# A change to a kernel

A Trainium2 kernel in raw Bass. Each change is traced through the code before it is run; then its result is given, and at the end why.

## The inputs

From the reference program:

~~~python
kernel_name = 'mk_hybrid_d2_jaxref_r8_2926e0'
~~~

The reference program's inputs, by name, type and shape:

~~~text
L0_attn_a_x: float32 [1, 2048, 128]
L0_attn_a_w_qkv: float32 [384, 128]
L0_attn_a_w_out: float32 [128, 128]
L0_attn_a_q_norm_w: float32 [8]
L0_attn_a_k_norm_w: float32 [8]
L0_attn_b_W_qk: float32 [128, 256]
L0_attn_b_b_qk: float32 [256]
L0_attn_b_W_v: float32 [128, 256]
L0_attn_b_b_v: float32 [256]
L0_attn_b_W_g: float32 [128, 256]
L0_attn_b_b_g: float32 [256]
L0_attn_b_W_o: float32 [256, 128]
L0_attn_b_b_o: float32 [128]
L0_ffn_Win: float32 [128, 64]
L0_ffn_bin_: float32 [64]
L0_ffn_W1: float32 [64, 16]
L0_ffn_b1: float32 [64, 16]
L0_ffn_W2: float32 [64, 16]
L0_ffn_b2: float32 [64]
L0_ffn_Wout: float32 [64, 128]
L0_ffn_bout: float32 [128]
L1_attn_a_W_qkv: float32 [384, 128]
L1_attn_a_W_out: float32 [128, 128]
L1_attn_b_time_decay: float32 [128]
L1_attn_b_time_first: float32 [128]
L1_attn_b_time_mix_k: float32 [1, 1, 128]
L1_attn_b_time_mix_v: float32 [1, 1, 128]
L1_attn_b_time_mix_r: float32 [1, 1, 128]
L1_attn_b_Wk: float32 [128, 128]
L1_attn_b_Wv: float32 [128, 128]
L1_attn_b_Wr: float32 [128, 128]
L1_attn_b_Wo: float32 [128, 128]
L1_ffn_ln1_w: float32 [128]
L1_ffn_ln1_b: float32 [128]
L1_ffn_ln2_w: float32 [128]
L1_ffn_ln2_b: float32 [128]
L1_ffn_conv_w: float32 [128, 1, 3]
L1_ffn_attn_w: float32 [128, 384]
L1_ffn_proj_w: float32 [128, 128]
L1_ffn_router_w: float32 [128, 4]
L1_ffn_expert_wv: float32 [4, 128, 1024]
L1_ffn_expert_proj: float32 [4, 512, 128]
~~~

## The kernel

This version passes the check below. Parts that the changes do not touch are left out, as marked.

~~~python
import numpy as np
import concourse.bass as bass
from concourse import mybir
from contextlib import ExitStack
F32 = mybir.dt.float32
BF16 = mybir.dt.bfloat16
ACT = mybir.ActivationFunctionType
ALU = mybir.AluOpType
AX = mybir.AxisListType
T, C, H = 2048, 128, 16
P = 128
NT = T // P
D = C // H
BANK = 512
QC = BANK // P
NQ = T // BANK
NEG = -1e30
PARTS = 3
KROWS = PARTS * PARTS * D
SHIFT = 2
# ... lines 21 to 25 left out
        self.sem, self.sent = sem, 0
    def at(self, n):
        return n + self.sent if self.sent else n
    def done(self, n):
        self.sent += n
class Kernel:
    def __init__(self, nc, ctx):
        self.nc, self.ctx, self.counters, self.count = nc, ctx, {}, 0
    def counter(self, name):
        if name not in self.counters:
            self.counters[name] = Counter(self.ctx.enter_context(self.nc.semaphore(name)))
        return self.counters[name]
    def sb(self, name, shape, dtype=F32, ctx=None):
        self.count += 1
        return (ctx or self.ctx).enter_context(self.nc.sbuf_tensor(f"{name}_{self.count}", shape, dtype))
    def ps(self, name, shape, ctx, dtype=F32):
        self.count += 1
        return ctx.enter_context(self.nc.psum_tensor(f"{name}_{self.count}", shape, dtype))
class Chain:
    def __init__(self, eng, counter):
        self.eng, self.counter, self.n = eng, counter, 0
    def __call__(self, ins):
        self.n += 1
        ins.then_inc(self.counter.sem, 1)
        self.eng.wait_ge(self.counter.sem, self.counter.at(self.n))
def bcast(ap, axis, n):
    a = ap.unsqueeze(axis)
    shape = list(a.shape)
    shape[axis] = n
    return a.broadcast_to(shape)
def load_stage(k, d, w):
    nc = k.nc
    with ExitStack() as ctx:
        maskf = k.sb("mask_f32", [P, P], F32, ctx)
        tp = k.ps("weight_t", [P, BANK], ctx)
        loaded, turned, kept = k.counter("loaded"), k.counter("weights_turned"), k.counter("weights_kept")
# ... lines 62 to 72 left out
        with nc.Block() as block:
            @block.sync
            def _(sp):
                with nc.allow_non_contiguous_dma(reason="per-channel vectors"):
                    for dst, src in plain:
                        sp.dma_start(dst, src).then_inc(loaded.sem, 16)
                sp.wait_ge(loaded.sem, loaded.at(16 * len(plain)))
            @block.tensor
            def _(pe):
                pe.wait_ge(loaded.sem, loaded.at(16 * len(plain)))
# ... lines 83 to 90 left out
            def _(dve):
                dve.wait_ge(loaded.sem, loaded.at(16 * len(plain)))
# ... lines 93 to 139 left out
        at = slice(half * M0, half * M0 + M0)
# ... lines 141 to 149 left out
def layer_norm(k, src, dst, ident, dst_t=None, affine=None, eps=1e-5):
    nc = k.nc
    with ExitStack() as ctx:
# ... lines 153 to 160 left out
        rows, turned, kept = ([k.counter(f"ln_{what}_{n}") for n in names] for what in ("rows", "turned", "kept"))
        half = NQ // 2
        with nc.Block() as block:
            @block.vector
            def _(dve):
# ... lines 166 to 176 left out
                for q in range(half):
# ... lines 178 to 180 left out
                    ins.then_inc(rows[0].sem, 1)
# ... lines 182 to 190 left out
            def _(act):
# ... lines 192 to 194 left out
                for q in range(half, NQ):
                    for i in range(QC * q, QC * q + QC):
                        ins = nc.scalar.activation(dst[:, i, :], src[:, i, :], ACT.Identity, bias=shift[:, i:i + 1], scale=rstd[:, i:i + 1])
                    ins.then_inc(rows[1].sem, 1)
# ... lines 199 to 207 left out
            def _(pe):
                if dst_t is not None:
                    for n in range(half):
                        for who in range(2):
                            q = n + who * half
                            pe.wait_ge(rows[who].sem, rows[who].at(n + 1))
# ... lines 214 to 297 left out
def project_stage(k, jobs, add_to=False):
    nc = k.nc
    with ExitStack() as ctx:
# ... lines 301 to 303 left out
        with nc.Block() as block:
            @block.tensor
            def _(pe):
                for n, ((chunks, dst, bias), i) in enumerate(units):
                    if n >= 8:
                        pe.wait_ge(kept.sem, kept.at(n - 7))
                    width = chunks[0][1].shape[-1]
# ... lines 311 to 315 left out
            def _(dve):
                for n, ((chunks, dst, bias), i) in enumerate(units):
                    width = chunks[0][1].shape[-1]
# ... lines 319 to 329 left out
def qkv_stage(k, w, jobs, qkv, parts_dram, mode, loads=()):
# ... lines 331 to 338 left out
    with ExitStack() as ctx:
        parts = k.sb("parts", [P, 2, 2, PARTS, QC, C], BF16, ctx)
# ... lines 341 to 345 left out
        loaded = k.counter("loaded")
# ... lines 347 to 365 left out
        def wait_raw(eng, c):
            eng.wait_ge(evacuated.sem, evacuated.at(NU * c + NU))
        def rotate(eng, chain, s, c, tmp):
            cos, sin = (t[:, tiles(c), :] for t in tables["qk"[s]])
# ... lines 370 to 375 left out
        def make_ready(eng, chain, s, c, tmp):
            if mode == "decay":
                xs = x_of(s, c).rearrange("p t (h d) -> p t h d", d=D)
                table = w["qdecay" if s == 0 else "kdecay"][:, tiles(c), :]
                last = eng.tensor_tensor(xs, xs, bcast(table, 3, D), ALU.mult)
            else:
                if c > 0:
                    eng.wait_ge(ready[s].sem, ready[s].at(c))
                last = rotate(eng, chain, s, c, tmp)
            if norm:
                chain(last)
            else:
                last.then_inc(ready[s].sem, 1)
        def normalise(eng, s, c):
            xs = x_of(s, c).rearrange("p t (h d) -> p t h d", d=D)
            eng.tensor_tensor(xs, xs, bcast(rms[:, c, :, s, :], 3, D), ALU.mult).then_inc(ready[s].sem, 1)
        with nc.Block() as block:
            @block.tensor
            def _(pe):
                def project(c):
                    for n in range(NU * c, NU * c + NU):
# ... lines 397 to 399 left out
                        width = chunks[0][1].shape[-1]
# ... lines 401 to 421 left out
            def copy_out(eng, copy, a, c):
                eng.wait_ge(turned[a].sem, turned[a].at(c + 1))
                copy(turned_sb[:, :, a, c * BANK:(c + 1) * BANK], tp[a][:]).then_inc(copied[a].sem, 1)
            @block.scalar
            def _(act):
                for n in range(NQ + 2):
                    c = n - 1
                    if 0 <= c < NQ:
                        for s in range(2):
# ... lines 431 to 433 left out
                            nc.scalar.copy(parts[:, c % 2, s, 0], x_of(s, c)).then_inc(rounded[0].sem, 1)
# ... lines 435 to 444 left out
                    if 0 <= c < NQ:
                        for s in range(2):
# ... lines 447 to 449 left out
                            nc.scalar.copy(parts[:, c % 2, s, 1], rest[:, c % 2, s]).then_inc(rounded[1].sem, 1)
# ... lines 451 to 456 left out
            def cut_rest(eng, ops, s, c):
                if 0 <= c < NQ:
                    eng.wait_ge(rounded[0].sem, rounded[0].at(2 * c + s + 1))
                    ops.tensor_tensor(rest[:, c % 2, s], x_of(s, c), parts[:, c % 2, s, 0], ALU.subtract).then_inc(left[s].sem, 1)
            def cut_last(eng, ops, s, c):
                if 0 <= c < NQ:
                    eng.wait_ge(rounded[1].sem, rounded[1].at(2 * c + s + 1))
                    if c >= 2:
                        eng.wait_ge(turned[2].sem, turned[2].at(c - 1))
                    ops.tensor_tensor(parts[:, c % 2, s, 2], rest[:, c % 2, s], parts[:, c % 2, s, 1], ALU.subtract).then_inc(left[s].sem, 1)
# ... lines 467 to 519 left out
            def _(sp):
                with nc.allow_non_contiguous_dma(reason="per-channel vectors"):
                    for dst, src in loads:
                        sp.dma_start(dst, src).then_inc(loaded.sem, 16)
                for c in range(NQ):
                    for a in range(PARTS):
                        sp.wait_ge(copied[a].sem, copied[a].at(c + 1))
                    cols = slice(c * BANK, (c + 1) * BANK)
                    for s in range(2):
                        sp.dma_start(parts_dram[s][:, :, cols], turned_sb[:, s, :, cols]).then_inc(stored.sem, 16)
                sp.wait_ge(stored.sem, stored.at(16 * 2 * NQ))
                if loads:
                    sp.wait_ge(loaded.sem, loaded.at(16 * len(loads)))
# ... lines 533 to 549 left out
HG = 4
NG = H // HG
GBUFS = 2
UNITS = [(g, j if g % 2 == 0 else NQ - 1 - j) for g in range(NG) for j in range(NQ)]
LOAD_STEPS = 10
def attention_plan():
    steps = [(u, kt) for u, (_, j) in enumerate(UNITS) for kt in range(QC * (j + 1))]
    first = [min(t for t, (v, _) in enumerate(steps) if v == u) for u in range(len(UNITS))]
    last = [max(t for t, (v, _) in enumerate(steps) if v == u) for u in range(len(UNITS))]
# ... lines 559 to 568 left out
    ends = [last[(g + 1) * NQ - 1] for g in range(NG)]
    free = [ends[g - GBUFS] + LOAD_STEPS if g >= GBUFS else -1 for g, _ in UNITS]
    ring, at = [], 0
    for t in range(-1, len(steps)):
        for half in range(2):
            for u in range(len(UNITS)):
                if t == last[u] + 3 and half == 1:
# ... lines 576 to 584 left out
    for u in range(len(UNITS)):
        if last[u] + 3 >= len(steps):
            ring.append((len(steps), 1, "out", u, None))
    assert at == len(stream)
    return steps, first, last, ring
LATE = 3
def attention_stage(k, w, v, parts_dram, scale, y):
    nc = k.nc
    STEPS, FIRST, LAST, RING = attention_plan()
    NU, NS = len(UNITS), len(STEPS)
    RBANKS, PSLOTS = 3, 6
    ROWS = KROWS + SHIFT
    counts = []
# ... lines 598 to 604 stand in the diff
        mx = k.sb("row_max", [P, HG * QC], F32, ctx)
        mxb = k.sb("row_max_parts", [P, 2, SHIFT * HG * QC], BF16, ctx)
        mxt = k.sb("row_max_turned", [SHIFT * HG * QC, 2, P], BF16, ctx)
        ot = k.sb("out_turned", [P, BANK], F32, ctx)
        masked = k.sb("masked_scores", [P, 2, BANK], F32, ctx)
        rden = k.sb("inv_denominator", [P, 2, QC, HG], F32, ctx)
        ring = [k.ps(f"stat{n}", [P, BANK], ctx) for n in range(RBANKS)]
# ... lines 612 to 619 stand in the diff
        scored, expd, pv_done = k.counter("scores_ready"), k.counter("probs_ready"), k.counter("pv_done")
        out_copied, cut = k.counter("pv_copied_out"), k.counter("probs_masked")
        v_cleared, v_ready, acc_cleared = k.counter("v_cleared"), k.counter("v_ready"), k.counter("acc_cleared")
        NL = PARTS * (HG + 1) * 16
        NPOOL = 5 * 16
        q_rows = parts_dram[0].rearrange("(h d) a t -> h a d t", d=D)
        k_rows = parts_dram[1].rearrange("(g h d) a t -> g (d a) h t", h=HG, d=D)
        OWN = [n for n, item in enumerate(RING) if item[2] == "max" and item[4][2] == UNITS[item[3]][1]]
        DIAG = [t for t, (u, kt) in enumerate(STEPS) if kt >= QC * UNITS[u][1]]
        def first_col(t):
            u, kt = STEPS[t]
# ... lines 631 to 645 stand in the diff
            def _(sp):
# ... lines 647 to 653 stand in the diff
                    g, j = UNITS[u]
                    sp.wait_ge(stat_used.sem, stat_used.at(at + 1))
# ... lines 656 to 668 stand in the diff
                todo += [(LAST[(g - GBUFS + 1) * NQ - 1] + 1, 0, g) for g in range(GBUFS, NG)]
                for _, is_shift, what in sorted(todo):
                    if is_shift:
                        load_shift(what)
                    else:
# ... lines 674 to 682 stand in the diff
                        tile = probs[:, (2 * t + hp) % PSLOTS, :, 0:P]
                        nc.gpsimd.affine_select(tile, tile, [[0, 2], [1, P]], ALU.is_ge, 0.0, base=0, channel_multiplier=-1).then_inc(cut.sem, 1)
            @block.scalar
            def _(act):
                load_q(act, 0, Q_ROWS[2:7], FIRST_COLS, begun)
                load_q(act, 0, Q_ROWS[2:7], OTHER_COLS, loaded[0])
                act.wait_ge(v_cleared.sem, v_cleared.at(1))
                nc.scalar.copy(v9[:, :, :, 0:D], v[:, :, 2 * C:3 * C].rearrange("p t (h d) -> p t h d", d=D)).then_inc(v_ready.sem, 1)
                def copy_out(u):
                    act.wait_ge(pv_done.sem, pv_done.at(LAST[u] + 1))
                    if u >= 1:
                        at = [n for n, item in enumerate(RING) if item[2] == "out" and item[3] == u - 1][0]
                        act.wait_ge(stat_full.sem, stat_full.at(at + 1))
                    nc.scalar.copy(ot[:], acc[:]).then_inc(out_copied.sem, 1)
                for t in range(NS):
                    for hp in range(2):
                        n = 2 * t + hp
# ... lines 700 to 702 left out
                        width = BANK - first_col(t)
                        nc.scalar.activation(probs[:, n % PSLOTS, :, 0:width], sc[hp][:, :, 0:width], ACT.Exp, scale=scale).then_inc(expd.sem, 1)
                        if hp == 0 and t - 2 in LAST:
# ... lines 706 to 708 left out
            def _(pe):
                def max_unit(n, u, h, s, c):
                    g, j = UNITS[u]
                    b, at = g % GBUFS, j * BANK + s * P
# ... lines 713 to 719 stand in the diff
                    rows = SHIFT * HG * QC
                    nc.tensor.transpose(ring[n % RBANKS][0:rows, 0:P // 2].bitcast(BF16), mxb[:, u % 2, :], w["ident16"][:]).then_inc(stat_full.sem, 1)
                def out_unit(n, u):
                    for i in range(QC):
                        last = nc.tensor.transpose(ring[n % RBANKS][:, i * P:(i + 1) * P], ot[:, i * P:(i + 1) * P], w["ident"][:])
                    last.then_inc(stat_full.sem, 1)
                def fill_ring(t, half):
                    for n, (at, which, kind, u, arg) in enumerate(RING):
                        if (at, which) != (t, half):
                            continue
                        if kind == "max" and arg == (0, 0, 0):
                            g = UNITS[u][0]
                            if u == 0:
                                pe.wait_ge(begun.sem, begun.at(NL - NPOOL))
                                pe.wait_ge(by_pool[0].sem, by_pool[0].at(NPOOL))
                            else:
# ... lines 736 to 741 stand in the diff
                            pe.wait_ge(out_copied.sem, out_copied.at(u + 1))
                        if n >= RBANKS:
                            pe.wait_ge(stat_used.sem, stat_used.at(n + 1 - RBANKS))
                        if kind == "max":
                            max_unit(n, u, *arg)
                        elif kind == "shift":
# ... lines 748 to 750 left out
                def scores(t, hp):
                    u, kt = STEPS[t]
                    g, j = UNITS[u]
                    b, f = g % GBUFS, first_col(t)
                    if hp == 0 and t == FIRST[u]:
# ... lines 756 to 762 stand in the diff
                    u, kt = STEPS[t]
                    g, j = UNITS[u]
                    f = first_col(t)
# ... lines 766 to 769 left out
                    for h in range(HG):
                        last = nc.tensor.matmul(acc[32 * h:32 * h + D + 1, f:BANK], v9[:, kt, g * HG + h, :], probs[:, (2 * t + h // 2) % PSLOTS, h % 2, 0:BANK - f],
                                                start=kt == 0, stop=kt == QC * j + QC - 1, tile_position=(0, 32 * h))
# ... lines 773 to 779 stand in the diff
                pe.wait_ge(acc_cleared.sem, acc_cleared.at(1))
                for t in range(NS):
                    pe.wait_ge(expd.sem, expd.at(2 * t + 1))
# ... lines 783 to 790 left out
                    fill_ring(t, 1)
                pv(NS - 1)
                fill_ring(NS, 1)
# ... lines 794 to 800 stand in the diff
                    dve.wait_ge(max_step.sem, max_step.at(chain.n))
                def max_unit(n, u, h, s, c):
                    j = UNITS[u][1]
                    col = h * QC + s
                    into = mpart[:, u % 2, col, c:c + 1]
                    if c == j:
                        width = (s + 1) * P
# ... lines 808 to 810 left out
                        nc.vector.tensor_tensor_reduce(masked[:, at % 2, 0:width], ring[n % RBANKS][:, 0:width], w["mask_row"][:, BANK - width:BANK], 1.0, NEG,
# ... lines 812 to 814 left out
                    if (h, s, c) == (HG - 1, QC - 1, j):
                        dve.wait_ge(stat_used.sem, stat_used.at(n + 1))
                        row_max(u)
                def row_max(u):
                    j = UNITS[u][1]
                    high, low = (mxb[:, u % 2, :].rearrange("p (h n i) -> p n h i", n=SHIFT, i=QC)[:, n] for n in range(SHIFT))
# ... lines 821 to 824 left out
                def shift_unit(n, u):
                    if u >= 2:
                        dve.wait_ge(shift_in[u % 2].sem, shift_in[u % 2].at(HG * 16 * (u // 2)))
                    rows = mxt.shape[0]
                    nc.vector.tensor_copy(mxt[:, u % 2, :], ring[n % RBANKS][0:rows, 0:P // 2].bitcast(BF16)).then_inc(stat_used.sem, 1)
                def out_unit(n, u):
                    g, j = UNITS[u]
                    o = ring[n % RBANKS][:].rearrange("p (t h x) -> p t h x", h=HG, x=32)
                    step(nc.vector.reciprocal(rden[:, u % 2], o[:, :, :, D]))
                    dst = y[:, j * QC:(j + 1) * QC, g * HG * D:(g + 1) * HG * D].rearrange("p t (h d) -> p t h d", d=D)
                    nc.vector.tensor_tensor(dst, o[:, :, :, 0:D], bcast(rden[:, u % 2], 3, D), ALU.mult).then_inc(stat_used.sem, 1)
                for n, (_, _, kind, u, arg) in enumerate(RING):
# ... lines 837 to 839 left out
                    elif kind == "shift":
# ... lines 841 to 843 left out
                counts.append(chain.n)
        begun.done(NL - NPOOL)
        for sig in by_pool:
# ... lines 847 to 854 stand in the diff
        stat_used.done(len(RING))
        max_step.done(counts[0])
        max_ready.done(NU)
# ... lines 858 to 862 left out
        for sig in (v_cleared, v_ready, acc_cleared):
            sig.done(1)
def spline_ffn_stage(k, w, xn_t, x):
    nc = k.nc
    HALF = T // 2
    with ExitStack() as ctx:
# ... lines 869 to 875 left out
        with nc.Block() as block:
            @block.tensor
            def _(pe):
                for c in range(2):
                    for half in range(2):
                        ins = nc.tensor.matmul(sp_in[half * M0:half * M0 + M0, c, :], w["Win"][:],
                                               xn_t[:, half * HALF + c * BANK:half * HALF + (c + 1) * BANK], start=True, stop=True,
                                               tile_position=(0, half * M0))
# ... lines 884 to 906 left out
            def _(pool):
                nc.gpsimd.tensor_tensor(x[:], x[:], bcast(w["bout"][:], 1, NT), ALU.add).then_inc(biased.sem, 1)
# ... lines 909 to 929 left out
        biased.done(1)
        out_used.done(NQ)
def chunk_stage(k, w, kk, v, q_t, k_t, width, keep, out, inner=True):
# ... lines 933 to 939 stand in the diff
        ks = k.sb("tile_k", [P, SLOTS, P], F32, ctx)
        vs = k.sb("tile_v", [P, SLOTS, H, 32 if inner else width], F32, ctx)
        state = k.sb("state", [P, SLOTS, VW], F32, ctx)
        o_ps = [k.ps(f"tile_out_ps{n}", [P, BANK], ctx) for n in range(2)]
# ... lines 944 to 950 stand in the diff
            st_ps = [k.ps(f"tile_scores_ps{n}", [P, BANK], ctx) for n in range(NB)]
        staged, masked, s_full = k.counter("tile_staged"), k.counter("tile_masked"), k.counter("tile_scored")
        o_ready, o_used, u_ready, u_kept = k.counter("tile_out"), k.counter("tile_out_used"), k.counter("state_grown"), k.counter("state_kept")
        spread_act, cleared = k.counter("tile_spread_act"), k.counter("tile_v_cleared")
# ... lines 955 to 957 left out
        with nc.Block() as block:
            @block.gpsimd
            def _(pool):
                def body(i, slot, first=False):
                    if not first:
                        pool.wait_ge(o_ready.sem, o_ready.at(i - (SLOTS - 1)))
                    nc.gpsimd.tensor_copy(qts[:, slot, :], q_t[:, bass.ds(i * P, P)]).then_inc(staged.sem, 1)
                    if inner:
                        nc.gpsimd.tensor_copy(kts[:, slot, :], k_t[:, bass.ds(i * P, P)]).then_inc(staged.sem, 1)
                        pool.wait_ge(staged.sem, staged.at(i * NS + 1))
                        nc.gpsimd.tensor_tensor(qx[:, slot, 0:HP, :], bcast(qts[:, slot, :], 1, HP), bcast(w["headmask"][:, 0:HP], 2, P), ALU.mult).then_inc(staged.sem, 1)
                    if inner:
                        nc.gpsimd.tensor_copy(ks[:, slot, :], kk[:, bass.ds(i, 1), :]).then_inc(staged.sem, 1)
                        nc.gpsimd.tensor_copy(vs[:, slot, :, 0:width], v[:, bass.ds(i, 1), :].rearrange("p o (h e) -> p (o h) e", e=width)).then_inc(staged.sem, 1)
                if inner:
                    nc.gpsimd.memset(vs[:], 0.0).then_inc(cleared.sem, 1)
                    pool.wait_ge(cleared.sem, cleared.at(1))
                for slot in range(SLOTS):
                    body(slot, slot, first=True)
                with pool.Fori(1, NT // SLOTS) as n:
                    for slot in range(SLOTS):
                        body(SLOTS * n + slot, slot)
            @block.tensor
            def _(pe):
                def scores(i, slot, first=False):
# ... lines 983 to 985 left out
                        pe.wait_ge(staged_v.sem, staged_v.at(i + 1))
                    if inner:
                        if not first:
# ... lines 989 to 996 stand in the diff
                    pe.wait_ge(masked.sem, masked.at(i * NB + NB))
                    if not first:
                        pe.wait_ge(pv_copied.sem, pv_copied.at(i))
                    for h in range(H):
                        g, j = h % QC, h // QC
                        ins = nc.tensor.matmul(pv_ps[32 * g:32 * g + 32, j * P:(j + 1) * P], vs[:, slot, h, :], sm[:, slot % 2, j, g * P:(g + 1) * P],
                                               start=True, stop=True, tile_position=(0, 32 * g))
                    ins.then_inc(pv_ready.sem, 1)
                def finish(i, slot, first_two=False):
# ... lines 1006 to 1009 left out
                    if inner:
                        pe.wait_ge(pv_copied.sem, pv_copied.at(i + 1))
                        rows = w["ident"][:].rearrange("p (g e) -> p g e", e=32)[:, :, 0:width]
                        for j in range(H // QC):
                            ins = nc.tensor.matmul(o[:, j * QC * width:(j + 1) * QC * width].rearrange("p (g e) -> p g e", e=width),
                                                   ot[:, j * P:(j + 1) * P], rows, start=False, stop=j == H // QC - 1)
                    ins.then_inc(o_ready.sem, 1)
                def body(i, slot, step=None):
                    scores(i, slot, first=step == 0)
                    if step is None or step >= 2:
                        finish(i - 2, (slot - 2) % SLOTS, first_two=step in (2, 3))
                    if inner and step != 0:
                        within(i - 1, (slot - 1) % SLOTS, first=step == 1)
                for i in range(SLOTS):
                    body(i, i, step=i)
                with pe.Fori(1, NT // SLOTS) as n:
                    for slot in range(SLOTS):
# ... lines 1027 to 1032 left out
            def _(dve):
                nc.vector.memset(state[:, 0, :], 0.0).then_inc(u_kept.sem, 1)
                def stage_k(i, slot, first=False):
                    if not first:
                        dve.wait_ge(o_ready.sem, o_ready.at(i - (SLOTS - 1)))
# ... lines 1038 to 1041 left out
                def body(i, slot, first_two=False, early=False, last=False, ahead=True):
                    par = slot % 2
                    if inner:
                        for b in range(NB):
                            dve.wait_ge(s_full.sem, s_full.at(i * NB + (b + 1)))
                            if b == 0 and not first_two:
                                dve.wait_ge(pv_ready.sem, pv_ready.at(i - 1))
                            nc.vector.tensor_tensor(sm[:, par, b, :].rearrange("p (j t) -> p j t", t=P), st_ps[b][:].rearrange("p (j t) -> p j t", t=P),
                                                    bcast(w["keep_kq"][:], 1, QC), ALU.mult).then_inc(masked.sem, 1)
                    if not last:
# ... lines 1052 to 1054 left out
                        nc.vector.tensor_tensor(state[:, (slot + 1) % SLOTS, :], u_ps[:, 0:VW], keep, ALU.mult).then_inc(u_kept.sem, 1)
                    if not inner and ahead:
                        stage_k(i + 2, (slot + 2) % SLOTS, first=first_two)
                for i in range(SLOTS):
                    body(i, i, first_two=i < 2, early=i < 3)
                with dve.Fori(1, NT // SLOTS - 1) as n:
                    for slot in range(SLOTS):
                        body(SLOTS * n + slot, slot)
                for slot in range(SLOTS):
                    body(NT - SLOTS + slot, slot, last=slot == SLOTS - 1, ahead=slot < 2)
            @block.scalar
# ... lines 1066 to 1072 stand in the diff
                    act.wait_ge(pv_ready.sem, pv_ready.at(i + 1))
                    if not first:
                        act.wait_ge(o_ready.sem, o_ready.at(i))
                    nc.scalar.copy(ot[:], pv_ps[:]).then_inc(pv_copied.sem, 1)
# ... lines 1077 to 1079 left out
                if inner:
                    for slot in range(SLOTS):
                        spread_heads(slot, slot)
                def stage_v(i, slot):
                    nc.scalar.copy(vs[:, slot, :, 0:width], v[:, bass.ds(i, 1), :].rearrange("p o (h e) -> p (o h) e", e=width)).then_inc(staged_v.sem, 1)
                if not inner:
                    for slot in range(SLOTS):
                        stage_v(slot, slot)
                def body(i, slot, first=False, more=True):
                    if inner:
                        copy_pv(i, first=first)
                        if more:
                            spread_heads(i + SLOTS, slot)
                    take_out(i, slot % 2)
                    if not inner and more:
                        stage_v(i + SLOTS, slot)
                body(0, 0, first=True)
                for slot in range(1, SLOTS):
                    body(slot, slot)
                with act.Fori(1, NT // SLOTS - 1) as n:
                    for slot in range(SLOTS):
                        body(SLOTS * n + slot, slot)
# ... lines 1102 to 1178 left out
def retention_heads_stage(k, w, v, parts_dram, part, diag, ret):
    nc = k.nc
    LONG = 2 * BANK
    ACTU = [(i, 0, min(i * P, LONG)) for i in range(5, NT)]
    DVEU = []
    for i in range(1, NT):
        at = 0 if i < 5 else LONG
# ... lines 1186 to 1188 left out
    ND = NT // QC
# ... lines 1190 to 1193 left out
    with ExitStack() as ctx:
# ... lines 1195 to 1203 left out
        loaded = [k.counter(f"ret_rows_loaded{n}") for n in range(2)]
        a_full, a_used, d_full, d_used = (k.counter("abs_" + n) for n in ("act_full", "act_used", "dve_full", "dve_used"))
        v_ready, abs_ready = k.counter("ret_v_ready"), k.counter("own_abs_ready")
        o_ready, o_used, cleared = k.counter("own_out_ready"), k.counter("own_out_used"), k.counter("abs_cleared")
# ... lines 1208 to 1216 left out
        with nc.Block() as block:
            @block.sync
            def _(sp):
                def body(h, par, first=False):
                    if not first:
                        sp.wait_ge(a_full.sem, a_full.at(h * NA - NA))
                        sp.wait_ge(d_full.sem, d_full.at(h * NV - NV))
                    for a in range(PARTS):
                        at = slice(a * PARTS * D, (a + 1) * PARTS * D)
                        sp.dma_start(qm[at, par, :], bcast(q_rows[h, a], 0, PARTS)).then_inc(loaded[par].sem, 16)
                        sp.dma_start(km[at, par, :], k_rows[h]).then_inc(loaded[par].sem, 16)
# ... lines 1228 to 1233 left out
            def _(pool):
                nc.gpsimd.memset(part[:], 0.0).then_inc(cleared.sem, 1)
                pool.wait_ge(cleared.sem, cleared.at(1))
                nc.gpsimd.memset(twice[:], 0.0).then_inc(cleared.sem, 1)
                pool.wait_ge(cleared.sem, cleared.at(2))
                nc.gpsimd.memset(twice[:, VD:VD + 1], 2.0).then_inc(cleared.sem, 1)
                pool.wait_ge(cleared.sem, cleared.at(3))
                nc.gpsimd.memset(vh[:], 0.0).then_inc(cleared.sem, 1)
                pool.wait_ge(cleared.sem, cleared.at(4))
                nc.gpsimd.memset(vh[:, :, :, VD:VD + 1], -1.0).then_inc(cleared.sem, 1)
                pool.wait_ge(cleared.sem, cleared.at(5))
# ... lines 1245 to 1257 left out
            def _(pe):
# ... lines 1259 to 1276 left out
                def body(h, turn, par, first=False, second=False):
                    pe.wait_ge(loaded[par].sem, loaded[par].at(turn * NL + NL))
                    for kind, n in order:
                        if kind == "a":
# ... lines 1281 to 1283 left out
                            i, at, width = ACTU[n]
# ... lines 1285 to 1297 left out
                        else:
                            i, at, width = DVEU[n - ND]
# ... lines 1300 to 1314 left out
            def _(act):
                act.wait_ge(cleared.sem, cleared.at(1))
# ... lines 1317 to 1335 left out
            def _(dve):
                dve.wait_ge(cleared.sem, cleared.at(1))
# ... lines 1338 to 1343 left out
                def body(h, par, first=False, first_two=False):
                    for n in range(NV):
# ... lines 1346 to 1352 left out
                        else:
                            i, at, width = DVEU[n - ND]
# ... lines 1355 to 1378 left out
def retention_norm_stage(k, w, part, diag, ret, gate, x):
    nc = k.nc
    eps = float(np.finfo(np.float32).eps)
    with ExitStack() as ctx:
# ... lines 1383 to 1387 left out
        with nc.Block() as block:
# ... lines 1389 to 1394 left out
            def _(pool):
                nc.gpsimd.tensor_tensor(gate[:], gate[:], ret[:], ALU.mult).then_inc(gated.sem, 1)
                nc.gpsimd.tensor_tensor(x[:], x[:], bcast(w["b_o"][:], 1, NT), ALU.add).then_inc(biased.sem, 1)
# ... lines 1398 to 1528 left out
        for sig in (max_ready, den_ready, num_ready, add_ready):
# ... lines 1530 to 1652 left out
def store_stage(k, x, out):
    nc = k.nc
    stored = k.counter("stored")
    with nc.Block() as block:
        @block.sync
        def _(sp):
            sp.dma_start(out.rearrange("o (t p) c -> p (o t) c", p=P), x[:]).then_inc(stored.sem, 16)
            sp.wait_ge(stored.sem, stored.at(16))
# ... lines 1661 to 1738 left out
def build(nc, d, out):
    ctx = ExitStack()
    with ctx:
        k = Kernel(nc, ctx)
# ... lines 1743 to 1749 stand in the diff
            ("w_o_r", [P, 2, C], F32), ("b_o", [P, C], F32),
            ("Win", [P, M0], F32), ("bin", [P, 1], F32), ("W1", [P, INNER], F32), ("b1", [P, INNER], F32),
            ("W2", [P, INNER], F32), ("b2", [P, 1], F32), ("Wout", [P, C], F32), ("bout", [P, C], F32),
            ("mix", [P, 3], F32), ("decay", [P, 1], F32), ("first", [P, 1], F32),
# ... lines 1754 to 1756 left out
        parts_dram = [nc.dram_tensor(f"{n}_parts", (C, PARTS, T), BF16, kind="Internal").ap() for n in "qk"]
# ... lines 1758 to 1777 left out
def shape_constants():
    t = np.arange(T, dtype=np.float32)
    freq = (1.0 / np.float32(10000.0) ** (np.arange(0, D // 2, dtype=np.float32) * np.float32(2.0) / np.float32(D))).astype(np.float32)
    ang = (t[:, None] * freq[None, :]).astype(np.float32)
    cos, sin = np.cos(ang), np.sin(ang)
    def tiles(a):
        return np.ascontiguousarray(a.reshape(NT, P, -1).transpose(1, 0, 2)).astype(np.float32)
    n = np.arange(P)
    head = np.arange(H, dtype=np.float64)
    gamma = np.log1p(-2.0 ** (-5.0 - head))
    pos = np.arange(T, dtype=np.float64)[:, None]
    decay_sum = -np.expm1(gamma * (pos + 1)) / -np.expm1(gamma)
    row = n // D
    return {
        "c_mask_qk": np.where(n[None, :] > n[:, None], NEG, 0.0).astype(np.float32),
        "c_keep_kq": (n[:, None] <= n[None, :]).astype(np.float32),
# ... lines 1794 to 1800 stand in the diff
        "c_kdecay": tiles(np.exp(gamma * (T // 2 - pos))),
    }
def kernel(**inputs):
# ... lines 1804 to 1818 left out
~~~

## The check

Each version is built for the chip and then run in the instruction-level simulator with its race detector on. The run must end, and the outputs must be finite and agree with the reference within bounds. A version can fail by a data race, a semaphore race, a deadlock, NaN or inf, wrong values, a read of memory that it has not written, or a refusal by the build. The simulator fills memory that was never written with NaN and refuses most reads of bytes that still belong to an earlier tile. The race detector takes semaphore waits and drains, with what follows from them, as order. Queue order serves between TensorE's matmuls and transposes, except in the row-tile case below; on another engine it does not order a compute instruction's write after an earlier compute instruction's read, whatever the distance. It also counts as data races, when nothing orders them, two engines on one PSUM bank and 32-partition quadrant, reads included; two matmuls from different row tiles of one tiling mode into one bank and quadrant; and two Pool instructions in which different Q7 cores both read or both write the same 16 partitions, the cores being counted from each operand's start partition. A wait on an engine's compute instruction covers its earlier compute instructions. Most reads of SBUF or PSUM bytes last written under another tensor's name are refused, padding included.

## Change 1, to the kernel above

~~~diff
--- before.py
+++ after.py
@@ -598,7 +598,6 @@
     with ExitStack() as ctx:
         uq = k.sb("group_q", [P, GBUFS, HG, T], BF16, ctx)
         uk = k.sb("group_k", [P, GBUFS, HG, T], BF16, ctx)
-        minus = k.sb("minus_one", [SHIFT, BANK], BF16, ctx)
         probs = k.sb("probs", [P, PSLOTS, 2, BANK], F32, ctx)
         v9 = k.sb("v_ones", [P, NT, H, D + 1], F32, ctx)
         mpart = k.sb("max_part", [P, 2, HG * QC, NQ], F32, ctx)
@@ -612,8 +611,9 @@
         sc = [k.ps(f"score{n}", [P, 2, BANK], ctx) for n in range(2)]
         acc = k.ps("pv", [P, BANK], ctx)
         loaded, begun = [k.counter(f"group_loaded{b}") for b in range(GBUFS)], k.counter("first_block_loaded")
+        cleared = [k.counter(f"shift_rows_cleared{b}") for b in range(GBUFS)]
         by_pool = [k.counter(f"rows_loaded_by_pool{n}") for n in range(2)]
-        minus_ready, minus_loaded = k.counter("minus_ready"), k.counter("minus_loaded")
+        q_padded, k_padded = k.counter("q_rows_padded"), k.counter("k_rows_padded")
         shift_in = [k.counter(f"shift_rows_loaded{n}") for n in range(2)]
         stat_full, stat_used = k.counter("stat_bank_full"), k.counter("stat_bank_used")
         max_step, max_ready = k.counter("max_step"), k.counter("row_max_ready")
@@ -631,15 +631,20 @@
             return max(0, kt - QC * UNITS[u][1]) * P
         def loads_of(g):
             return NL * (g // GBUFS + 1) - (0 if g % GBUFS else NPOOL)
-        def load_k(eng, g, cols, sig):
-            for a in range(PARTS):
+        def load_k(eng, g, parts, cols, sig):
+            for a in parts:
                 at = slice(a * PARTS * D, (a + 1) * PARTS * D)
                 eng.dma_start(uk[at, g % GBUFS, :, cols], k_rows[g][:, :, cols]).then_inc(sig.sem, 16)
         def load_q(eng, g, rows, cols, sig):
             for h, a in rows:
                 at = slice(a * PARTS * D, (a + 1) * PARTS * D)
                 eng.dma_start(uq[at, g % GBUFS, h, cols], bcast(q_rows[g * HG + h, a][:, cols], 1, PARTS)).then_inc(sig.sem, 16)
-        Q_ROWS = [(h, a) for h in range(HG) for a in range(PARTS)]
+        def wait_padded(eng, piece):
+            eng.wait_ge(q_padded.sem, q_padded.at(piece + 1))
+            eng.wait_ge(k_padded.sem, k_padded.at(piece + 1))
+        PADDED = slice(64, P)
+        PIECES = [(0, slice(0, BANK)), (0, slice(BANK, T)), (1, slice(0, T))]
+        Q_ROWS = [(h, a) for a in range(PARTS) for h in range(HG)]
         FIRST_COLS, OTHER_COLS, ALL_COLS = slice(0, BANK), slice(BANK, T), slice(0, T)
         with nc.Block() as block:
             @block.sync
@@ -647,7 +652,10 @@
                 def load_group(g):
                     if g >= GBUFS:
                         sp.wait_ge(scored.sem, scored.at(2 * LAST[(g - GBUFS + 1) * NQ - 1] + 2))
-                    load_k(sp, g, ALL_COLS, loaded[g % GBUFS])
+                        sp.dma_start(uq[KROWS:ROWS, g % GBUFS, :, :], uq[P - SHIFT:P, g % GBUFS, :, :]).then_inc(cleared[g % GBUFS].sem, 16)
+                    else:
+                        wait_padded(sp, 2)
+                    load_k(sp, g, range(PARTS), ALL_COLS, loaded[g % GBUFS])
                     load_q(sp, g, Q_ROWS, ALL_COLS, loaded[g % GBUFS])
                 def load_shift(u):
                     at = [n for n, item in enumerate(RING) if item[2] == "shift" and item[3] == u][0]
@@ -656,13 +664,11 @@
                     for h in range(HG):
                         rows = uq[KROWS:ROWS, g % GBUFS, h, j * BANK:(j + 1) * BANK].rearrange("n (i q) -> n i q", q=P)
                         sp.dma_start(rows, mxt[h * SHIFT * QC:(h + 1) * SHIFT * QC, u % 2, :]).then_inc(shift_in[u % 2].sem, 16)
-                load_k(sp, 0, FIRST_COLS, begun)
-                load_q(sp, 0, Q_ROWS[0:2], FIRST_COLS, begun)
-                sp.wait_ge(minus_ready.sem, minus_ready.at(1))
-                ones = uk[KROWS:ROWS].rearrange("r b h t -> r (b h t)").rearrange("r (c t) -> r c t", t=BANK)
-                sp.dma_start(ones, bcast(minus[:], 1, GBUFS * HG * NQ)).then_inc(minus_loaded.sem, 16)
-                load_k(sp, 0, OTHER_COLS, loaded[0])
-                load_q(sp, 0, Q_ROWS[0:2], OTHER_COLS, loaded[0])
+                for piece, (cols, sig) in enumerate(((FIRST_COLS, begun), (OTHER_COLS, loaded[0]))):
+                    load_k(sp, 0, (0, 1), cols, sig)
+                    load_q(sp, 0, Q_ROWS[0:2], cols, sig)
+                    wait_padded(sp, piece)
+                    load_k(sp, 0, (2,), cols, sig)
                 load_shift(0)
                 load_group(1)
                 todo = [(item[0], 1, item[3]) for item in RING if item[2] == "shift" and item[3] > 0]
@@ -674,9 +680,19 @@
                         load_group(what)
             @block.gpsimd
             def _(pool):
-                load_q(pool, 0, Q_ROWS[7:], FIRST_COLS, by_pool[0])
+                def pad_k(piece):
+                    b, cols = PIECES[piece]
+                    nc.gpsimd.memset(uk[PADDED, b, :, cols], -1.0).then_inc(k_padded.sem, 1)
+                pad_k(0)
+                load_q(pool, 0, Q_ROWS[7:8], FIRST_COLS, by_pool[0])
+                wait_padded(pool, 0)
+                load_q(pool, 0, Q_ROWS[8:], FIRST_COLS, by_pool[0])
+                pad_k(1)
+                load_q(pool, 0, Q_ROWS[7:8], OTHER_COLS, by_pool[1])
+                wait_padded(pool, 1)
+                load_q(pool, 0, Q_ROWS[8:], OTHER_COLS, by_pool[1])
                 nc.gpsimd.memset(v9[:], 1.0).then_inc(v_cleared.sem, 1)
-                load_q(pool, 0, Q_ROWS[7:], OTHER_COLS, by_pool[1])
+                pad_k(2)
                 for n, t in enumerate(DIAG):
                     for hp in range(2):
                         pool.wait_ge(expd.sem, expd.at(2 * t + hp + 1))
@@ -713,7 +729,7 @@
                     own = c == j
                     width = (s + 1) * P if own else BANK
                     out = ring[n % RBANKS]
-                    last = nc.tensor.matmul(out[:, 0:width], uq[0:KROWS, b, h, at:at + P], uk[0:KROWS, b, h, c * BANK:c * BANK + width],
+                    last = nc.tensor.matmul(out[:, 0:width], uq[:, b, h, at:at + P], uk[:, b, h, c * BANK:c * BANK + width],
                                             start=True, stop=True)
                     last.then_inc(stat_full.sem, 1)
                 def shift_unit(n, u):
@@ -736,6 +752,10 @@
                                 pe.wait_ge(loaded[g % GBUFS].sem, loaded[g % GBUFS].at(loads_of(g)))
                             if u == 1:
                                 pe.wait_ge(by_pool[1].sem, by_pool[1].at(NPOOL))
+                            if g >= GBUFS:
+                                pe.wait_ge(cleared[g % GBUFS].sem, cleared[g % GBUFS].at(16 * (g // GBUFS)))
+                            elif u < 2 or g == 1:
+                                wait_padded(pe, 2 if g else u)
                         elif kind == "shift":
                             pe.wait_ge(max_ready.sem, max_ready.at(u + 1))
                         elif kind == "out":
@@ -756,7 +776,7 @@
                         pe.wait_ge(shift_in[u % 2].sem, shift_in[u % 2].at(HG * 16 * (u // 2 + 1)))
                     for i in range(2):
                         h = 2 * hp + i
-                        last = nc.tensor.matmul(sc[hp][:, i, 0:BANK - f], uk[0:ROWS, b, h, kt * P:(kt + 1) * P], uq[0:ROWS, b, h, j * BANK + f:(j + 1) * BANK],
+                        last = nc.tensor.matmul(sc[hp][:, i, 0:BANK - f], uk[:, b, h, kt * P:(kt + 1) * P], uq[:, b, h, j * BANK + f:(j + 1) * BANK],
                                                 start=True, stop=True)
                     last.then_inc(scored.sem, 1)
                 def pv(t):
@@ -773,7 +793,6 @@
                     last.then_inc(pv_done.sem, 1)
                 fill_ring(-1, 0)
                 fill_ring(-1, 1)
-                pe.wait_ge(minus_loaded.sem, minus_loaded.at(16))
                 for hp in range(2):
                     scores(0, hp)
                 pe.wait_ge(v_ready.sem, v_ready.at(1))
@@ -794,7 +813,8 @@
             @block.vector
             def _(dve):
                 chain = Chain(dve, max_step)
-                nc.vector.memset(minus[:], -1.0).then_inc(minus_ready.sem, 1)
+                for b, cols in PIECES:
+                    nc.vector.memset(uq[PADDED, b, :, cols], 0.0).then_inc(q_padded.sem, 1)
                 nc.vector.memset(acc[:], 0.0).then_inc(acc_cleared.sem, 1)
                 def step(ins):
                     chain(ins)
@@ -847,8 +867,10 @@
             sig.done(NPOOL)
         for b in range(GBUFS):
             loaded[b].done(loads_of(NG - GBUFS + b))
-        minus_ready.done(1)
-        minus_loaded.done(16)
+        for sig in (q_padded, k_padded):
+            sig.done(len(PIECES))
+        for b in range(GBUFS):
+            cleared[b].done(16 * (NG // GBUFS - 1))
         for sig in shift_in:
             sig.done(HG * 16 * NU // 2)
         stat_full.done(len(RING))
@@ -933,7 +955,7 @@
     nc = k.nc
     VW = H * width
     NB = H * P // BANK
-    HP = H // 2
+    HP = QC // 2
     SLOTS = 4
     with ExitStack() as ctx:
         qts = k.sb("tile_q_t", [P, SLOTS, P], F32, ctx)
@@ -944,7 +966,7 @@
         u_ps = k.ps("state_ps", [P, BANK], ctx)
         if inner:
             kts = k.sb("tile_k_t", [P, SLOTS, P], F32, ctx)
-            qx = k.sb("tile_q_heads", [P, SLOTS, H, P], F32, ctx)
+            qx = k.sb("tile_q_heads", [P, SLOTS, QC, P], F32, ctx)
             sm = k.sb("tile_scores", [P, 2, NB, BANK], F32, ctx)
             ot = k.sb("tile_out_turned", [P, BANK], F32, ctx)
             pv_ps = k.ps("tile_pv_ps", [P, BANK], ctx)
@@ -989,8 +1011,9 @@
                             pe.wait_ge(masked.sem, masked.at(i * NB))
                         pe.wait_ge(spread_act.sem, spread_act.at(i + 1))
                         for b in range(NB):
-                            nc.tensor.matmul(st_ps[b][:], kts[:, slot, :], qx[:, slot, b * QC:(b + 1) * QC, :].rearrange("p j t -> p (j t)"),
-                                             start=True, stop=True).then_inc(s_full.sem, 1)
+                            rows = slice(b * QC * D, (b + 1) * QC * D)
+                            nc.tensor.matmul(st_ps[b][:], kts[rows, slot, :], qx[rows, slot, :, :].rearrange("p j t -> p (j t)"),
+                                             start=True, stop=True, tile_position=(b * QC * D, 0)).then_inc(s_full.sem, 1)
                     pe.wait_ge(u_kept.sem, u_kept.at(i + 1))
                     nc.tensor.matmul(u_ps[:, 0:VW].rearrange("p (h e) -> p h e", e=width), ks[:, slot, :], vs[:, slot, :, 0:width], start=first, stop=True, skip_group_check=True).then_inc(u_ready.sem, 1)
                 def within(i, slot, first=False):
@@ -1066,7 +1089,7 @@
             def _(act):
                 def spread_heads(i, slot):
                     act.wait_ge(staged.sem, staged.at(i * NS + 1))
-                    for h in range(HP, H):
+                    for h in range(HP, QC):
                         ins = nc.scalar.activation(qx[:, slot, h, :], qts[:, slot, :], ACT.Copy, scale=w["headmask"][:, h:h + 1])
                     ins.then_inc(spread_act.sem, 1)
                 def copy_pv(i, first=False):
@@ -1743,7 +1766,7 @@
         w = {name: k.sb(name, shape, dtype) for name, shape, dtype in [
             ("X", [P, NT, C], F32), ("wT", [P, 12, C], F32), ("ident", [P, P], F32), ("ident16", [P, P], BF16),
             ("mask_row", [P, BANK], F32), ("keep_kq", [P, P], F32),
-            ("cos", [P, NT, D], F32), ("sin", [P, NT, D], F32), ("headmask", [P, H], F32),
+            ("cos", [P, NT, D], F32), ("sin", [P, NT, D], F32), ("headmask", [P, QC], F32),
             ("bd16", [P, H * VD], F32), ("bd9", [P, H * (D + 1)], F32),
             ("qdecay", [P, NT, H], F32), ("kdecay", [P, NT, H], F32), ("qn", [P, D], F32), ("kn", [P, D], F32),
             ("w_qkv_r", [P, BANK], F32), ("b_qkv_r", [P, BANK], F32), ("w_g", [P, H * VD], F32), ("b_g", [P, H * VD], F32),
@@ -1794,7 +1817,7 @@
         "c_ident": np.eye(P, dtype=np.float32),
         "c_cos": tiles(np.concatenate([cos, cos], 1)),
         "c_sin": tiles(np.concatenate([-sin, sin], 1)),
-        "c_headmask": (row[:, None] == np.arange(H)[None, :]).astype(np.float32),
+        "c_headmask": (row[:, None] % QC == np.arange(QC)[None, :]).astype(np.float32),
         "c_bd16": (row[:, None] == np.arange(H * VD)[None, :] // VD).astype(np.float32),
         "c_bd9": (row[:, None] == np.arange(H * (D + 1))[None, :] // (D + 1)).astype(np.float32),
         "c_qdecay": tiles(np.exp(gamma * (pos - T // 2)) / np.sqrt(decay_sum)),
~~~

### Trace

1. The hunks, in order.
- `minus` removed.
- New counters `cleared[b]`, `q_padded`, `k_padded`.
- `load_k` takes `parts`; `wait_padded`, `PADDED = slice(64, P)` and `PIECES` added; `Q_ROWS` becomes part-major.
- `load_group`: for g ≥ 2 an SBUF-to-SBUF DMA copies `uq` rows 126:128 onto rows 72:74 and increments `cleared`; for g = 1 `wait_padded(sp, 2)`.
- SP's first loads are split around `wait_padded`.
- Pool: `pad_k` memsets `uk[64:128]` to -1, interleaved with `load_q`; the `v9` memset moves later.
- `max_unit` and `scores` contract over all 128 partitions.
- PE waits on `cleared` or on the padding; the `minus_loaded` wait goes.
- DVE memsets `uq[64:128]` to 0 in three pieces.
- `done` bookkeeping.
- `chunk_stage`: `HP = 2`, `qx` has 4 heads, row-tiled score matmuls, `headmask` is `[P, QC]`.

2. Constants: D = 8, KROWS = 72, ROWS = 74, QC = NQ = NG = NB = 4. Part a occupies rows 24a to 24a+24, so only part 2 (48:72) overlaps `PADDED`, on rows 64:72. NL = 240, NPOOL = 80.

3. Does a part-2 load race with a memset of rows 64:72? `Q_ROWS` indices 0–3 have a = 0, 4–7 have a = 1, 8–11 have a = 2. SP's `Q_ROWS[0:2]`, ACT's `[2:7]` and Pool's `[7:8]` write rows below 48. Pool's `Q_ROWS[8:]` follows `wait_padded(pool, 0)` for columns 0:512 and `wait_padded(pool, 1)` for 512:2048. SP's `load_k(sp, 0, (2,), ...)` follows `wait_padded(sp, piece)`. Group 1 follows `wait_padded(sp, 2)`, value 3 on both counters. Each overlapping load has its wait.

4. Counts. `begun`: SP 2 + 2 + 1 DMAs, ACT 5, total 10 × 16 = 160 = NL − NPOOL. `by_pool[n]`: 1 + 4 = 5 DMAs = 80. `loaded[0]` reaches 160 = `loads_of(0)`, then 400 = `loads_of(2)`; `loaded[1]` reaches 240 and 480. `cleared[b]` gets one DMA, 16; the wait is `16 * (g // GBUFS)` = 16 and `done` is 16. `q_padded` and `k_padded` each come from one compute engine, three increments, `done(3)`. All totals match.

5. Wait cycle? DVE's three memsets open its stream with no wait. Pool's `pad_k(0)` and `pad_k(1)` precede its own waits on them. `pad_k(2)` precedes the DIAG loop's waits on `expd`. ACT's `v_cleared` wait is met by a memset that depends only on padding. SP's `load_shift(0)` needs unit 0's maxima, which need `begun`, `by_pool[0]` and piece 0. No cycle forms.

6. Values. `max_unit` now sums rows 72:128 too: `uq` is 0 there and `uk` is −1, adding 0, provided rows 72:74 of the query block hold zero. `scores` gets shift × (−1) from rows 72:74, as with `minus`, and 0 × (−1) from 74:128. Apart from DVE's padding memsets, only `load_shift` and the clear write `uq` above row 72. `uk` rows 72:128 stay −1.

7. Is `uq` row 72:74 read by `max_unit` unordered with `load_shift`? `load_shift(u)` writes columns of block j after `sp.wait_ge(stat_used..., at + 1)`. That copy follows PE's shift transpose, which follows `max_ready` and unit u's max matmuls. Other units of the group read other query blocks. The zero memset precedes through PE's `wait_padded(pe, u)` for u = 0, 1 and `wait_padded(pe, 2)` for g = 1. Units 2 and 3 come later on PE than the wait in unit 1. That chain orders the shift write after memset and reads.

8. Buffer reuse, g = 2, b = 0. The clear follows `sp.wait_ge(scored..., 2 * LAST[3] + 2)`: all group 0 scores are done, and so the earlier max matmuls. Group 0's shift DMAs completed, since `scores` waited on `shift_in`. Its source, rows 126:128, was written under `uq` by the DVE memset, known to PE before those scores. Its destination 72:74 is disjoint from rows 0:72 of the loads. PE waits `cleared[0] >= 16` at arg (0, 0, 0) of u = 8, before any max matmul of the group; `load_shift(8)` descends from those matmuls. For g = 3 the same holds with `LAST[7]` and `cleared[1]`. Stale shifts are gone before they are read.

9. Removed `minus_loaded` wait: the −1 rows now come from `pad_k`, covered by the `wait_padded` calls in `fill_ring`, which precede the scores of each unit through the max, shift chain.

10. Pool neighbours. `pad_k` operands start at partition 64; the `v9` memset and `affine_select` start at 0. Counted from each start partition, different cores write partitions 64–127 in these instructions. Do they share bytes? `pad_k` writes `uk`, the others write `v9` and `probs`. The three `pad_k` pieces share a start partition and have disjoint columns. `wait_padded(pool, 1)` also separates `pad_k(1)` from the `v9` memset; `pad_k(2)` follows the `v9` memset without a wait, on different bytes. No memory is common to that pair, which leaves only a wide reading of the core rule as a risk.

11. Chunk stage, values. With `row % QC == j`, partition rows 32b to 32b+32 hold heads 4b to 4b+3, and column j keeps head 4b+j. The old `st_ps[b]` slice j was head `b * QC + j`. The products agree. Pool writes `qx[..., 0:2, :]`, ACT writes heads 2 and 3, so all four slices are written; increments on `staged` and `spread_act` are unchanged.

12. Row tiles. `tile_position=(b * QC * D, 0)` is 0, 32, 64, 96, equal to the start partitions of `kts[rows]` and `qx[rows]`. The Trainium skill, "TensorE: Matmul & The Clock Gate", requires that match and allows those four values. Each row tile writes its own bank `st_ps[b]`, 512 columns. The skill's "PSUM — Partial Sum Buffer" warns of different row tiles in one bank; bank b is only ever written by row tile b.

13. Does the `s_full` count still mean bank b is done? DVE waits `i * NB + (b + 1)`. Four concurrent tiles increment one counter. The TensorE page states that matmuls start and end in program order, tiled ones included, so value 4i + b + 1 names matmul b. Reuse of the banks is held by `pe.wait_ge(masked..., i * NB)`. The following full-array matmul writes `u_ps`, a separate bank.

14. The load of `headmask` lies in lines left out. SBUF use shrinks.

15. Weighing: no traced step ends in a fault. The riskiest new access is `max_unit` reading `uq` rows 72:74 on a reused buffer, closed by `pe.wait_ge(cleared[g % GBUFS].sem, ...)`. Next come the row-tiled matmuls, closed by one bank per tile, and the unwaited Pool pair of step 10. The version is expected to pass.

Verdict before the run: it passes the check (chance of passing: 73 in 100).

### Result

The version failed with a data race.

~~~text
RaceCondition: Serialization hazard (Pool instruction with Q7 core 4 writing SBUF partitions 64-79 then Pool instruction with Q7 core 0 writing SBUF partitions 64-79): the earlier instruction is Pool instruction #46 and engine Pool is only synchronized with Pool instructions through #40 when the current instruction issues; two Q7 cores both reading, or both writing, the same 16 SBUF partitions at the same time can corrupt data and hang the Pool engine (seen on trn2 hardware). Make the Pool engine wait for the earlier instruction's completion before it issues the current one.
Earlier instruction:
I-892 :  PL Memset out=[dt.float32@v_ones_76_set:[[2304, 128], [1, 2304]]] mode=Const constant=1065353216  update:S[v_cleared]++1
Current instruction:
I-893 :  PL Memset out=[dt.bfloat16@group_k_74_set+1056768:[[16384, 64], [1, 8192]]] mode=Const constant=49024  update:S[k_rows_padded]++1
~~~

## Trying a fix

Step 10 named this pair but dismissed it because the bytes differ; the hazard concerns partitions. The earlier instruction, the `v9` memset (#46), starts at partition 0, so core 4 writes 64-79. The current one, `pad_k(2)`, starts at 64, so core 0 writes 64-79. Pool's last wait, `wait_padded(pool, 1)`, covers it only through #40. The added `pad_k(2)` after the memset set this off. The same slip follows: `affine_select` starts at 0 and its first `expd` wait does not cover `pad_k(2)`. A repair must order `pad_k(2)` against both neighbours. Placing it before the memset, directly followed by `wait_padded(pool, 2)`, does so with one wait, since `pad_k(1)` has the same start partition and is already waited for.

~~~diff
--- before.py
+++ after.py
@@ -692,6 +692,7 @@
                 wait_padded(pool, 1)
                 load_q(pool, 0, Q_ROWS[8:], OTHER_COLS, by_pool[1])
+                pad_k(2)
+                wait_padded(pool, 2)
                 nc.gpsimd.memset(v9[:], 1.0).then_inc(v_cleared.sem, 1)
-                pad_k(2)
                 for n, t in enumerate(DIAG):
                     for hp in range(2):
~~~

All three padding memsets are complete before the `v9` memset, and `v9` and `affine_select` share the start partition 0, so no two cores meet on one partition group. The new wait needs three increments on each counter: DVE's come from unwaited memsets and Pool's precede the wait, so no cycle forms and no total changes. The remaining risk is a hidden fault, chiefly the `s_full` count over four row tiles in `chunk_stage`. Chance of passing: 77 in 100.

The patched version passed the check.

The pass confirms that ordering `pad_k(2)` before the `v9` memset removes the reported race, and the suspected `s_full` fault did not show; the patched version was not run on a chip. It is a cure: the wait for completion that the message asks for is there, with the order of the two memsets reversed. `wait_padded(pool, 2)` also waits on `q_padded`, more than this fault needs. That the first `expd` wait left `pad_k(2)` uncovered rests partly on left-out lines and was not tested alone.

## Why change 1 failed

The deciding rule is in the check's description: different Q7 cores, counted from each operand's start partition, may not both write the same 16 partitions unordered, whatever the bytes. Before the change, the Pool block's `v9` memset and `affine_select` both started at partition 0, so their cores matched.

The message says the hazard was seen on trn2. The Trainium skill, "GPSIMD Engine Reference", agrees that consecutive Pool instructions are no barrier between cores.

The trace in hindsight. Step 10 reached the pair and closed it on the wrong test. It noted that "different cores write partitions 64–127 in these instructions" and that "`pad_k(2)` follows the `v9` memset without a wait". It asked "Do they share bytes?" and called the core rule a risk only on "a wide reading". The check's plain wording speaks of the same 16 partitions, not of the same bytes.

The step also dismissed `affine_select` by bytes, without asking whether the first `expd` wait implies `k_padded` at 3. Step 15's expectation that the version would pass is therefore false, and it listed this pair last. The counts of step 4 recount correctly.

To carry over. When a change adds or moves a Pool instruction, check that semaphore waits or drains, or what follows from them, order it against every Pool instruction, adjacent or not, whose operand starts at a different partition, wherever both write, or both read, the same 16 partitions. Separate tensors do not clear the pair.
